# A change to a kernel

A Trainium2 kernel in raw Bass. Each change is traced through the code before it is run; then its result is given, and at the end why.

## The inputs

From the reference program:

~~~python
kernel_name = 'mk_decoder_preln_d2_seqx_r8_9af73f'
~~~

The reference program's inputs, by name, type and shape:

~~~text
x: float32 [64, 64, 128]
ctx_768: float32 [64, 64, 96]
L0_attn_W_in: float32 [512, 128]
L0_attn_conv_w: float32 [256, 1, 4]
L0_attn_conv_b: float32 [256]
L0_attn_W_x: float32 [40, 256]
L0_attn_W_dt: float32 [256, 8]
L0_attn_b_dt: float32 [256]
L0_attn_A_log: float32 [256, 16]
L0_attn_D: float32 [256]
L0_attn_W_out: float32 [128, 256]
L0_xattn_Wq: float32 [128, 128]
L0_xattn_bq: float32 [128]
L0_xattn_Wk: float32 [96, 128]
L0_xattn_bk: float32 [128]
L0_xattn_Wv: float32 [96, 128]
L0_xattn_bv: float32 [128]
L0_xattn_Wo: float32 [128, 128]
L0_xattn_bo: float32 [128]
L0_ffn_Wg: float32 [128, 8]
L0_ffn_W1: float32 [8, 128, 512]
L0_ffn_b1: float32 [8, 512]
L0_ffn_W2: float32 [8, 512, 128]
L0_ffn_b2: float32 [8, 128]
L1_attn_in_proj_weight: float32 [384, 128]
L1_attn_in_proj_bias: float32 [384]
L1_attn_out_proj_weight: float32 [128, 128]
L1_attn_out_proj_bias: float32 [128]
L1_xattn_Wq: float32 [128, 128]
L1_xattn_bq: float32 [128]
L1_xattn_Wk: float32 [96, 128]
L1_xattn_bk: float32 [128]
L1_xattn_Wv: float32 [96, 128]
L1_xattn_bv: float32 [128]
L1_xattn_Wo: float32 [128, 128]
L1_xattn_bo: float32 [128]
L1_ffn_router_w: float32 [8, 128]
L1_ffn_gate_w: float32 [8, 128, 256]
L1_ffn_gate_b: float32 [8, 256]
L1_ffn_up_w: float32 [8, 128, 256]
L1_ffn_up_b: float32 [8, 256]
L1_ffn_down_w: float32 [8, 256, 128]
L1_ffn_down_b: float32 [8, 128]
~~~

## The kernel

This version passes the check below. Parts that the changes do not touch are left out, as marked.

~~~python
import numpy as np
from contextlib import ExitStack
import concourse.bass as bass
from concourse import mybir
BATCH, SEQ, D, DC = 64, 64, 128, 96
TOKENS = BATCH * SEQ
P = 128
GROUP = 512
TILES = GROUP // P
GROUPS = TOKENS // GROUP
EXPERTS = 8
HEADS, HD = 16, 8
# ... lines 13 to 20 left out
    def __init__(self, sem, base=0):
        self.sem, self.base, self.n = sem, base, 0
# ... lines 23 to 34 left out
def bc(ap, axis, n):
    ap = ap.unsqueeze(axis)
    shape = list(ap.shape)
    shape[axis] = n
    return ap.broadcast_to(shape)
def rows(dram, g):
    return dram.rearrange("(n p) d -> p n d", p=P)[:, bass.ds(g * TILES, TILES), :]
class Memory:
# ... lines 43 to 45 left out
    def sb(self, name, shape, dt=F32):
        return self.ctx.enter_context(self.nc.sbuf_tensor(f"{self.prefix}_{name}", shape, dt))
    def ps(self, name, shape):
        return self.ctx.enter_context(self.nc.psum_tensor(f"{self.prefix}_{name}", shape, F32))
    def sem(self, name):
        self.sems.append(self.nc.alloc_semaphore(name=f"{self.prefix}_{name}"))
        return self.sems[-1]
# ... lines 53 to 72 left out
def layer_norm_moments(v, link, ln):
    v.tensor_tensor(ln.sum[:, :], ln.stats[:, :, 1], ln.stats[:, :, 4], ALU.add)
    v.tensor_tensor(ln.diff[:, :], ln.stats[:, :, 1], ln.stats[:, :, 4], ALU.subtract)
# ... lines 76 to 79 left out
def layer_norm_apply(v, x, ln, xn):
    for t in range(TILES):
        ins = v.tensor_scalar(xn[:, t, :], x[:, t, :], ln.mean[:, t:t + 1], ln.rstd[:, t:t + 1],
                              ALU.subtract, ALU.mult)
# ... lines 84 to 87 left out
def everything(t):
    return t[tuple(slice(None) for _ in t.shape)]
def sequence_rows(dram, half, g, n):
    return dram.rearrange("(s t u) d -> u s t d", u=2, t=BATCH // 2)[half, :, bass.ds(g * TILES, n * TILES), :]
def mamba_phase(nc, pre, w, src, x):
    N = 16
    RANK = 8
    TAPS = 4
    EXP_AND_LN = "natural_log_exp_and_others"
    PAD = TAPS - 1
    SEQS = GROUP // SEQ
    XD = 2 * N + RANK
    K = GROUPS * N
    CHUNKS = 4
    PER = N // CHUNKS
    DECAYS, DBXS, STATES, SCALED = 3, 4, 3, 3
    HALF = GROUP // 2
    with ExitStack() as ctx:
        m = Memory(nc, ctx, pre)
        ctx.callback(m.clear)
        ident = m.sb("ident", [P, P])
        w_in_t = m.sb("w_in_t", [D, 4, P])
        w_taps = m.sb("w_taps", [D, TAPS, 2, P])
        conv_b = m.sb("conv_b", [P, 2])
        w_x = m.sb("w_x", [P, 2, XD])
        w_dt = m.sb("w_dt", [RANK, 2, P])
        b_dt = m.sb("b_dt", [P, 2])
        a_neg = m.sb("a_neg", [P, 2, N])
        d_skip = m.sb("d_skip", [P, 2])
        w_out_t = m.sb("w_out_t", [P, 2, D])
# ... lines 118 to 121 left out
        xs = m.sb("xs", [P, 3, 2, GROUP])
# ... lines 123 to 125 left out
        e1 = m.sb("e1", [P, 2, GROUP])
        e1p = m.sb("e1p", [P, 2, GROUP])
        lnv = m.sb("lnv", [P, 2, GROUP])
        relu = m.sb("relu", [P, 2, GROUP])
        dt = m.sb("dt", [P, 2, 2, GROUP])
        u = m.sb("u", [P, 2, 2, GROUP])
        b_sb = m.sb("b_sb", [P, N, GROUP])
        dbx = m.sb("dbx", [P, DBXS, 2, GROUP])
# ... lines 134 to 139 left out
        rows_bc = nc.dram_tensor(f"{pre}_rows_bc", (2, 2 * N, GROUP), F32).ap()
        pA = m.ps("pA", [P, DECAYS, SEQS, SEQ])
        pT = m.ps("pT", [P, 2, 2, 2 * P])
        pY = m.ps("pY", [P, 2, HALF])
# ... lines 144 to 149 stand in the diff
        xd_psum, low_ready, c_psum, c_ready = m.sem("xd_psum"), m.sem("low_ready"), m.sem("c_psum"), m.sem("c_ready")
        bc_ready, bc_out = m.sem("bc_ready"), m.sem("bc_out")
        b_in = [m.sem(f"b_in{i}") for i in range(CHUNKS)]
        dt_psum, abs_ready, relu_ready = m.sem("dt_psum"), m.sem("abs_ready"), m.sem("relu_ready")
        soft_link, ln_ready = m.sem("soft_link"), m.sem("ln_ready")
        err_ready, fix_ready, dt_ready, u_ready = m.sem("err_ready"), m.sem("fix_ready"), m.sem("dt_ready"), m.sem("u_ready")
        da_ready, dbx_ready, scan_done = m.sem("da_ready"), m.sem("dbx_ready"), m.sem("scan_done")
        ta_psum, tb_psum, hc_ready, tb_used = m.sem("ta_psum"), m.sem("tb_psum"), m.sem("hc_ready"), m.sem("tb_used")
# ... lines 158 to 164 stand in the diff
            return slice((0, TILES, 2 * TILES)[part], (TILES, 2 * TILES, LANES)[part])
        def bank(name, g):
            first = {"xT": pM[:, 0, :], "x0": pM[:, 1, :], "x1": pT[:, 0, :, :].rearrange("p a b -> p (a b)"),
                     "xd": pT[:, 1, :, :].rearrange("p a b -> p (a b)"), "dt0": pM[:, 0, :], "dt1": pM[:, 1, :],
                     "c": pY[:, :, :].rearrange("p a b -> p (a b)"),
                     "z0": pT[:, 0, :, :].rearrange("p a b -> p (a b)"),
                     "z1": pT[:, 1, :, :].rearrange("p a b -> p (a b)")}
            side = {"xd": 0, "yB": 1, "dt0": 0, "dt1": 1, "c": 0, "z0": 1, "z1": 0, "xT": 1, "out": 0, "x0": 1, "x1": 0}
            if g == 0 and name in first:
                return first[name]
            if g == 1 and name == "xT":
                return pM[:, 0, :]
            return pM[:, side[name], :]
        @block.sync
        def _(sp):
            def load(g, n, sem):
                sp.dma_start(x[:, g * TILES:(g + n) * TILES, :],
# ... lines 182 to 193 stand in the diff
                sp.dma_start(rows_bc[g % 2], bc_sb[:, :]).then_inc(bc_out, 16)
                sp.wait_ge(bc_out, 16 * (g + 1))
            def load_b(g, i):
                reach(sp, dbx_ready, (g - 1) * N + (i + 1) * PER)
                sp.dma_start(b_sb[:, i * PER:(i + 1) * PER, :],
                             rows_bc[g % 2, i * PER:(i + 1) * PER, :].partition_broadcast(P)).then_inc(b_in[i], 16)
# ... lines 200 to 206 left out
        def _(pool):
# ... lines 208 to 216 left out
            def normalised(g):
                pool.wait_ge(rstd_ready, 3)
                pool.wait_ge(xT_psum, g)
                for t in range(TILES):
                    n = g * TILES + t
                    ins = pool.tensor_scalar(xn[:, t, :], xg(g)[:, t, :], ln.mean[:, n:n + 1], ln.rstd[:, n:n + 1],
                                             ALU.subtract, ALU.mult)
                ins.then_inc(xn_ready, 1)
            def soft_fix(g):
                pool.wait_ge(ln_ready, g + 1)
                pool.wait_ge(err_ready, g + 1)
                pool.tensor_tensor(lnv[:, :, :], lnv[:, :, :], e1[:, :, :], ALU.subtract).then_inc(fix_ready, 1)
            def make_u(g):
                pool.wait_ge(dt_ready, g + 1)
                pool.wait_ge(xs_ready, g + 1)
                pool.tensor_tensor(u[:, g % 2, :, :], dt[:, g % 2, :, :], xs[:, g % 3, :, :],
                                   ALU.mult).then_inc(u_ready, 1)
                pool.wait_ge(u_ready, g + 1)
# ... lines 235 to 238 left out
            def times_b(k):
                g, n = k // N, k % N
                if n % PER == 0:
                    pool.wait_ge(b_in[n // PER], 16 * (g + 1))
                reach(pool, scan_done, 2 * (k - DBXS + 1))
                if n == 12 and g + 1 < GROUPS:
                    pool.wait_ge(err_ready, g + 2)
                pool.tensor_tensor(dbx[:, k % DBXS, :, :], u[:, g % 2, :, :], bc(b_sb[:, n, :], 1, 2),
                                   ALU.mult).then_inc(dbx_ready, 1)
# ... lines 248 to 258 stand in the diff
                    gate(c - 1)
                if n == 13 and c + 1 < GROUPS:
                    soft_fix(c + 1)
                if n == 15 and c + 1 < GROUPS:
                    make_u(c + 1)
            gate(GROUPS - 1)
        @block.vector
        def _(v):
# ... lines 267 to 270 left out
            def layer_norm(part):
# ... lines 272 to 277 left out
                mean_a, mean_b = ln.stats[:, at, 1], ln.stats[:, at, 4]
                v.tensor_tensor(ln.sum[:, at], mean_a, mean_b, ALU.add)
                v.tensor_tensor(ln.diff[:, at], mean_a, mean_b, ALU.subtract)
                link(v.tensor_tensor(ln.m2[:, at], ln.stats[:, at, 2], ln.stats[:, at, 5], ALU.add))
                v.tensor_scalar(ln.mean[:, at], ln.sum[:, at], 0.5, None, ALU.mult)
# ... lines 283 to 288 stand in the diff
                for t in range(TILES):
                    n = g * TILES + t
                    ins = v.tensor_scalar(xn[:, t, :], x[:, n, :], ln.mean[:, n:n + 1], ln.rstd[:, n:n + 1],
                                          ALU.subtract, ALU.mult)
                ins.then_inc(xn_ready, 1)
                v.wait_ge(xn_ready, g + 1)
            def rounding_of_1p(g):
                v.wait_ge(soft_link, 2 * g + 2)
                v.scalar_tensor_tensor(e1[:, :, :], e1p[:, :, :], -1.0, e1[:, :, :], ALU.add,
                                       ALU.subtract).then_inc(err_ready, 1)
            def make_dt(g):
                reach(v, da_ready, 2 * (g - 1) * N)
                reach(v, u_ready, g - 1)
                v.wait_ge(fix_ready, g + 1)
                v.wait_ge(relu_ready, 2 * g + 2)
                v.tensor_tensor(dt[:, g % 2, :, :], lnv[:, :, :], relu[:, :, :], ALU.add).then_inc(dt_ready, 1)
            def scan(k, half):
                v.wait_ge(da_ready, 2 * k + half + 1)
                if half == 0:
                    v.wait_ge(dbx_ready, k + 1)
                    reach(v, ta_psum, k - STATES + 1)
                    reach(v, tb_psum, k - STATES + 1)
                v.tensor_tensor_scan(h[:, k % STATES, half, :],
                                     pA[:, (2 * k + half) % DECAYS, :, :].rearrange("p b t -> p (b t)"),
                                     dbx[:, k % DBXS, half, :], 0.0, ALU.mult, ALU.add).then_inc(scan_done, 1)
# ... lines 314 to 328 left out
            def skip_first(g):
                v.wait_ge(y_psum, (g + 1) * N)
                reach(v, o_psum, g)
                for half in range(2):
                    ins = v.scalar_tensor_tensor(y_sum[:, half, 0:HALF], xs[:, g % 3, half, 0:HALF],
                                                 d_skip[:, half:half + 1], pY[:, half, :], ALU.mult, ALU.add)
                ins.then_inc(ya_used, 1)
            def skip_last(g):
                v.wait_ge(yb_psum, g + 1)
                for half in range(2):
                    ins = v.scalar_tensor_tensor(y_sum[:, half, HALF:GROUP], xs[:, g % 3, half, HALF:GROUP],
                                                 d_skip[:, half:half + 1],
                                                 bank("yB", g)[:, half * HALF:(half + 1) * HALF], ALU.mult, ALU.add)
                ins.then_inc(y_used, 1)
            def residual(g):
                v.wait_ge(o_psum, g + 1)
                v.tensor_tensor(xg(g), bank("out", g).rearrange("p (t d) -> p t d", d=D), xg(g),
# ... lines 346 to 365 stand in the diff
                    skip_first(c - 1)
                if k < K:
                    scan(k, 0)
                    scan(k, 1)
# ... lines 370 to 375 left out
                if c + 1 < GROUPS:
                    if n == 8:
                        rounding_of_1p(c + 1)
                    if n == 12:
                        make_dt(c + 1)
            skip_first(GROUPS - 1)
            skip_last(GROUPS - 1)
            residual(GROUPS - 1)
# ... lines 384 to 392 stand in the diff
                reach(act, z_psum, 2 * g)
                reach(act, xs_psum, 2 * g)
                act.wait_ge(xT_psum, g + 1)
                act.activation(xnT[:, :, PAD:PAD + SEQ], bank("xT", g).rearrange("p (b t) -> p b t", t=SEQ),
# ... lines 397 to 404 left out
            def silu_x(g):
                reach(act, y_used, g - 2)
                reach(act, u_ready, g - 2)
                for half in range(2):
                    act.wait_ge(xs_psum, 2 * g + half + 1)
                    ins = act.activation(xs[:, g % 3, half, :], bank(f"x{half}", g), ACT.Silu,
                                         bias=conv_b[:, half:half + 1])
                ins.then_inc(xs_ready, 1)
            def copy_rows(g):
                act.wait_ge(xd_psum, g + 1)
                reach(act, dt_psum, 2 * g)
# ... lines 416 to 424 left out
                act.wait_ge(c_ready, g + 1)
            def soft_half(g, half):
                reach(act, fix_ready, g)
                reach(act, dt_ready, g)
# ... lines 429 to 439 stand in the diff
                act.wait_ge(soft_link, 2 * g + 2)
                act.activation(lnv[:, :, :], e1p[:, :, :], ACT.Ln).then_inc(ln_ready, 1)
            def decay(k, half):
                g, n = k // N, k % N
                reach(act, scan_done, 2 * k + half - DECAYS + 1)
                act.activation(pA[:, (2 * k + half) % DECAYS, :, 1:SEQ],
                               dt[:, g % 2, half, :].rearrange("p (b t) -> p b t", t=SEQ)[:, :, 1:SEQ],
                               ACT.Exp, scale=a_neg[:, half, n:n + 1]).then_inc(da_ready, 1)
            def scale_c(k, t):
                g, n = k // N, k % N
                if t == 0:
                    act.wait_ge(ta_psum, k + 1)
                    reach(act, y_psum, k - SCALED + 1)
# ... lines 453 to 458 stand in the diff
            soft_half(0, 0)
            soft_half(0, 1)
            soft_exp(0)
            logarithm(0)
            copy_c(0)
            copy_z(0, 0)
            copy_z(0, 1)
            for k in range(K + 2):
                c, n = k // N, k % N
# ... lines 468 to 473 stand in the diff
                if k < K:
                    decay(k, 1)
                if 0 <= k - 2 < K:
                    scale_c(k - 2, 1)
# ... lines 478 to 494 left out
                        logarithm(c + 1)
                    if n == 10:
                        copy_z(c + 1, 1)
                if n == 11 and c + 2 < GROUPS:
# ... lines 499 to 509 stand in the diff
                    ins = pe.transpose(bank("xT", g)[:, t * P:(t + 1) * P], xn[:, t, :], ident[:, :])
                ins.then_inc(xT_psum, 1)
            def project_z(g, half):
                if g == 0:
                    pe.wait_ge(xs_ready, 1)
                    pe.wait_ge(bc_ready, 1)
                elif half == 0:
                    pe.wait_ge(relu_ready, 2 * g + 2)
                else:
                    pe.wait_ge(c_ready, g + 1)
                pe.matmul(bank(f"z{half}", g).rearrange("p (b t) -> p b t", t=SEQ), w_in_t[:, 2 + half, :],
                          xnT[:, :, PAD:PAD + SEQ], start=True, stop=True).then_inc(z_psum, 1)
            def project_x(g, half, taps):
                for tap in taps:
                    if tap == 0:
# ... lines 525 to 530 stand in the diff
                    ins = pe.matmul(bank(f"x{half}", g).rearrange("p (b t) -> p b t", t=SEQ), w_taps[:, tap, half, :],
                                    xnT[:, :, tap:tap + SEQ], start=(tap == 0), stop=(tap == TAPS - 1))
                    if tap == TAPS - 1:
                        ins.then_inc(xs_psum, 1)
            def project_bcdt(g):
                pe.wait_ge(xs_ready, g + 1)
                for half in range(2):
                    ins = pe.matmul(bank("xd", g)[0:XD, :], w_x[:, half, :], xs[:, g % 3, half, :], start=(half == 0),
                                    stop=(half == 1))
                ins.then_inc(xd_psum, 1)
            def project_dt(g, half):
# ... lines 542 to 546 left out
                pe.matmul(bank(f"dt{half}", g), w_dt[:, half, :], dt_low[:, :], start=True, stop=True).then_inc(dt_psum, 1)
            def turn_c(g):
                pe.wait_ge(bc_ready, g + 1)
                if g >= 1:
                    pe.wait_ge(relu_ready, 2 * g + 1)
                for t in range(TILES):
                    ins = pe.matmul(bank("c", g)[:, t * N:(t + 1) * N], bc_sb[:, t * P:(t + 1) * P],
                                    ident[0:2 * N, N:2 * N], start=True, stop=True)
                ins.then_inc(c_psum, 1)
            def turn_last(k):
                pe.wait_ge(scan_done, 2 * k + 2)
                reach(pe, tb_used, k)
                for t in range(2):
                    for half in range(2):
                        ins = pe.transpose(pT[:, 1, t, half * P:(half + 1) * P],
                                           h[:, k % STATES, half, (2 + t) * P:(3 + t) * P], ident[:, :])
                ins.then_inc(tb_psum, 1)
            def turn_first(k):
# ... lines 565 to 568 left out
                for t in range(2):
                    for half in range(2):
                        ins = pe.transpose(pT[:, 0, t, half * P:(half + 1) * P],
                                           h[:, k % STATES, half, t * P:(t + 1) * P], ident[:, :])
                ins.then_inc(ta_psum, 1)
            def add_state(k):
# ... lines 575 to 582 left out
                for t in range(2):
                    for half in range(2):
                        ins = pe.matmul(pY[:, half, t * P:(t + 1) * P], hc[:, k % SCALED, t, half * P:(half + 1) * P],
                                        ident[:, :], start=False, stop=(n == N - 1 and t == 1 and half == 1))
                ins.then_inc(y_psum, 1)
            def turn_sum(g):
                pe.wait_ge(tb_used, (g + 1) * N)
                if g + 2 < GROUPS:
                    pe.wait_ge(xs_ready, g + 3)
# ... lines 592 to 595 left out
                for t in range(2):
                    for half in range(2):
                        ins = pe.transpose(bank("yB", g)[:, half * HALF + t * P:half * HALF + (t + 1) * P],
                                           acc[:, g % 2, t, half * P:(half + 1) * P], ident[:, :])
                ins.then_inc(yb_psum, 1)
            def project_out(g, tiles):
# ... lines 602 to 606 left out
                for t in tiles:
                    for half in range(2):
                        ins = pe.matmul(bank("out", g)[:, t * P:(t + 1) * P], y_sum[:, half, t * P:(t + 1) * P],
                                        w_out_t[:, half, :], start=(half == 0), stop=(half == 1))
# ... lines 611 to 618 stand in the diff
            project_z(0, 0)
            project_z(0, 1)
            turn_c(0)
            turn_x(1)
            project_x(1, 0, range(TAPS))
            project_x(1, 1, range(TAPS))
# ... lines 625 to 675 left out
def sparse_ffn_phase(nc, pre, w, src, dst, gated):
# ... lines 677 to 684 left out
    slots = nc.dram_tensor(f"{pre}_slots", (E * CAP + BLOCK, ROW), F32).ap()
    answers = nc.dram_tensor(f"{pre}_answers", (2 * TOKENS, D), F32).ap()
    with ExitStack() as ctx:
        m = Memory(nc, ctx, pre)
        ctx.callback(m.clear)
        ident = m.sb("ident", [P, P])
# ... lines 691 to 710 left out
        both = m.sb("both", [P, 2, TILES, E], BF16)
# ... lines 712 to 725 left out
        before = m.sb("before", [1, BLOCKS])
# ... lines 727 to 738 left out
        bank = m.ps("bank", [P, 8, GROUP])
# ... lines 740 to 742 left out
        consts, bf_ready, ids_done = m.sem("consts"), m.sem("bf_ready"), m.sem("ids_done")
# ... lines 744 to 760 left out
        NW = 7
# ... lines 762 to 764 left out
        def _(sp):
# ... lines 766 to 770 left out
            for buf, name in ((ident, "ident"), (wr, pre + "_wr"), (rev, "rev"), (tri, "tri"), (region, "region"),
                              (ids, "ids"), (plan, "plan")):
                sp.dma_start(everything(buf), w[name]).then_inc(consts_in, 16)
# ... lines 774 to 783 left out
            for j in range(BLOCKS):
# ... lines 785 to 796 left out
                sp.dma_start(wbuf[:, j % WBUFS, :],
                             w[pre + "_wcat"].rearrange("e p c -> p e c")[:, bass.ds(e, 1), :].rearrange(
# ... lines 799 to 811 left out
        def _(pool):
# ... lines 813 to 823 left out
            pool.wait_ge(consts_in, 16 * NW)
# ... lines 825 to 845 left out
        def _(v):
            link = linker(v, Count(chain, 0))
            def layer_norm(lo, hi):
# ... lines 849 to 852 left out
                v.tensor_tensor(diff[:, lo:hi], stats[:, lo:hi, 1], stats[:, lo:hi, 4], ALU.subtract)
# ... lines 854 to 858 left out
            def normal(g):
                v.wait_ge(rstd_ready, 1 if g == 0 else 2)
                for t in range(TILES):
                    n = g * TILES + t
                    ins = v.tensor_scalar(line[:, g, 0, t, 0:D], x[:, n, :], mean[:, n:n + 1], rstd[:, n:n + 1],
                                          ALU.subtract, ALU.mult)
                ins.then_inc(xn_ready, 1)
            def choose(g):
                v.wait_ge(lg_psum, g + 1)
                lg = bank[:, L0 + g % 2, 0:TPG].rearrange("p (t e) -> p t e", e=E)
                revt = bc(rev[:, :], 1, TILES)
                oh1, oh2 = oh[:, 0, :, :], oh[:, 1, :, :]
                link(v.tensor_reduce(max1[:, :], lg, AX.X, ALU.max))
                link(v.tensor_tensor(lgs[:, g, :, :], lg, bc(max1[:, :], 2, E), ALU.subtract))
                link(v.scalar_tensor_tensor(key1[:, :, :], lgs[:, g, :, :], 0.0, revt, ALU.is_ge, ALU.mult))
                link(v.tensor_reduce(kmax1[:, :], key1[:, :, :], AX.X, ALU.max))
                link(v.tensor_tensor(oh1, key1[:, :, :], bc(kmax1[:, :], 2, E), ALU.is_equal))
                link(v.scalar_tensor_tensor(l2[:, :, :], oh1, -3e38, lgs[:, g, :, :], ALU.mult, ALU.add))
                link(v.tensor_reduce(max2[:, g, :], l2[:, :, :], AX.X, ALU.max))
                link(v.tensor_tensor(key2[:, :, :], l2[:, :, :], bc(max2[:, g, :], 2, E), ALU.is_equal))
                link(v.tensor_tensor(key2[:, :, :], key2[:, :, :], revt, ALU.mult))
                link(v.tensor_reduce(kmax2[:, :], key2[:, :, :], AX.X, ALU.max))
                link(v.tensor_tensor(oh2, key2[:, :, :], bc(kmax2[:, :], 2, E), ALU.is_equal))
# ... lines 882 to 889 left out
            def place(g):
                v.wait_ge(rank_psum, g + 1)
                rank = bank[:, R0 + g % 2, 0:TPG].rearrange("p (t e) -> p t e", e=E)
                link(v.tensor_tensor(full[:, :, :], rank, bc(region[:, :], 1, TILES), ALU.add))
                link(v.tensor_tensor(at[:, :, :, :], oh[:, :, :, :], bc(full[:, :, :], 1, 2), ALU.mult))
# ... lines 895 to 899 left out
            v.wait_ge(consts_in, 16 * NW)
# ... lines 901 to 915 left out
            link(v.tensor_tensor(over[:, :, :], bc(count[:, :], 2, 16), bc(plan[0:1, 0:16], 1, E), ALU.is_gt))
            link(v.tensor_reduce(nblk[:, :], over[:, :, :], AX.X, ALU.add))
            link(v.tensor_tensor(upto[:, :, :], plan[0:1, 16:16 + E * E].rearrange("p (a b) -> p a b", b=E),
                                 bc(nblk[:, :], 1, E), ALU.mult))
            link(v.tensor_reduce(incl[:, :], upto[:, :, :], AX.X, ALU.add))
            turn = plan[0:1, 16 + E * E:16 + E * E + BLOCKS]
            link(v.tensor_tensor(past[:, :, :], bc(turn, 2, E), bc(incl[:, :], 1, BLOCKS), ALU.is_ge))
            link(v.tensor_reduce(which[:, :], past[:, :, :], AX.X, ALU.add))
            link(v.tensor_tensor(past[:, :, :], past[:, :, :], bc(nblk[:, :], 1, BLOCKS), ALU.mult))
            link(v.tensor_reduce(before[:, :], past[:, :, :], AX.X, ALU.add))
            link(v.tensor_tensor(before[:, :], turn, before[:, :], ALU.subtract))
# ... lines 927 to 950 left out
            def answer(j):
                v.wait_ge(y_psum, j + 1)
                reach(v, y_out[j % XBUFS], 16 * SUBS * (j // XBUFS))
                v.tensor_tensor(yblk[:, j % XBUFS, :, :],
                                bank[:, Y0 + j % 2, 0:BLOCK].rearrange("p (s d) -> p s d", d=D),
                                bc(wbuf[:, j % WBUFS, W1 + W2 + MM:WCAT], 1, SUBS), ALU.add).then_inc(y_done, 1)
# ... lines 957 to 975 left out
        def _(act):
# ... lines 977 to 982 left out
            ins = act.activation(e2[:, :], max2[:, :, :].rearrange("p g t -> p (g t)"), ACT.Exp)
            if gated:
                ins = act.activation(ex[:, :, :].rearrange("p n e -> p (n e)"),
                                     lgs[:, :, :, :].rearrange("p g t e -> p (g t e)"), ACT.Exp)
# ... lines 987 to 1010 left out
        def _(pe):
            pe.wait_ge(consts_in, 16 * NW)
            def turn_x(g):
                pe.wait_ge(xn_ready, g + 1)
                reach(pe, xnT_ready, g - 1)
                for t in range(TILES):
                    ins = pe.transpose(bank[:, T0 + g % 2, t * P:(t + 1) * P], line[:, g, 0, t, 0:D], ident[:, :])
# ... lines 1018 to 1025 left out
            def ranks(g):
# ... lines 1027 to 1030 left out
                pe.matmul(out, ones_bf[:, :], bc(carry_bf[:, g % 2, :], 1, TILES), start=False, stop=False)
                for t in range(TILES - 1):
                    ins = pe.matmul(out[:, t + 1:TILES, :], ones_bf[:, :],
                                    bc(both[:, g % 2, t, :], 1, TILES - 1 - t), start=False, stop=(t == TILES - 2))
# ... lines 1035 to 1049 left out
            def turn_block(j):
                pe.wait_ge(xblk_in[j % XBUFS], 16 * (j // XBUFS + 1))
                reach(pe, bT_ready, j - 1)
                for s in range(SUBS):
                    ins = pe.transpose(bank[:, X0 + j % 2, s * P:(s + 1) * P], xblk[:, j % XBUFS, s, 0:D], ident[:, :])
# ... lines 1055 to 1100 left out
def attention_stage(nc, m, pre, w, x, bank, ident, ctxT=None, guarded=False):
# ... lines 1102 to 1134 left out
    if guarded:
# ... lines 1136 to 1144 left out
        alt_dram = nc.dram_tensor(f"{pre}_alt_all", (BATCH, D), F32).ap()
# ... lines 1146 to 1152 left out
    w_in = m.sem("w_in")
    kv_first, kv_rest = m.sem("kv_first"), m.sem("kv_rest")
    consts, setup, bias_psum, bias_ready = m.sem("consts"), m.sem("setup"), m.sem("bias_psum"), m.sem("bias_ready")
# ... lines 1156 to 1164 left out
    names = [(wq, pre + "_wq"), (wk, pre + "_wk"), (wv, pre + "_wv"), (wo, pre + "_wo"),
             (bq, pre + "_bq"), (bk, pre + "_bk"), (mask, "mask"), (bv_col, pre + "_bv_col"), (ident, "ident")]
    if guarded:
        names += [(wv_all, pre + "_wv_all")]
    NW = len(names) + 1
# ... lines 1170 to 1172 left out
    def sync_loads(sp):
        for buf, name in names[0::2]:
            sp.dma_start(everything(buf), w[name]).then_inc(w_in, 16)
# ... lines 1176 to 1190 left out
        for half in range(2):
# ... lines 1192 to 1195 left out
    def pool_start_guarded(pool):
# ... lines 1197 to 1202 left out
        pool.memset(everything(vd), 0.0).then_inc(consts, 1)
# ... lines 1204 to 1215 left out
    def pool_start(pool):
        pool.memset(ln.minus_half[:, :], -0.5).then_inc(consts, 1)
        pool.memset(everything(vd), 0.0).then_inc(consts, 1)
# ... lines 1219 to 1226 left out
    def pool_add_bias(pool, g):
# ... lines 1228 to 1233 left out
        pool.tensor_tensor(xg(g), xg(g), bc(bias[:, :], 1, TILES), ALU.add).then_inc(xb_ready, 1)
# ... lines 1235 to 1239 left out
    def less_max(v, n):
# ... lines 1241 to 1243 left out
        if guarded:
            v.wait_ge(lim_done, n + 1)
            v.scalar_tensor_tensor(out, s, -CLAMP, bc(smax[:, n % 4, :], 2, SEQ), ALU.max,
                                   ALU.subtract).then_inc(s_used, 1)
        else:
            v.wait_ge(max_done, n + 1)
            v.tensor_tensor(out, s, bc(smax[:, n % 4, :], 2, SEQ), ALU.subtract).then_inc(s_used, 1)
# ... lines 1251 to 1253 left out
    def normalise(v, q):
# ... lines 1255 to 1260 left out
        v.tensor_tensor(on[:, g % 2, 2 * k:2 * k + 2, :].rearrange("p t (h d) -> p t h d", d=HD),
                        o[:, :, :, 0:HD], bc(rden[:, :, :], 3, HD), ALU.mult).then_inc(o_used, 1)
    def residual(v, g, link=None):
# ... lines 1264 to 1266 left out
        if guarded:
            link(ins)
            v.wait_ge(mask_ready, 1)
            ins = v.copy_predicated(xg(g).rearrange("p t d -> p (t d)"),
                                    bc(nan_mask[:, 0:1].bitcast(I32)[:, 0], 1, GROUP),
# ... lines 1272 to 1278 left out
    def vector_start(v, link, x_wait):
# ... lines 1280 to 1283 left out
        v.wait_ge(w_in, 16 * NW)
        v.tensor_scalar(bq_scaled[:, :], bq[:, :], SCALE, None, ALU.mult)
        v.tensor_copy(bv_cols[:, :], bc(bv_col[:, 0], 1, P))
        v.tensor_scalar(bk_masked[:, :], mask[:, :], bk[:, 0:1], None, ALU.mult).then_inc(setup, 1)
# ... lines 1288 to 1294 left out
    def small_constants(v):
        v.wait_ge(w_in, 16 * NW)
        v.tensor_scalar(bq_scaled[:, :], bq[:, :], SCALE, None, ALU.mult)
        v.tensor_copy(bv_cols[:, :], bc(bv_col[:, 0], 1, P))
        v.tensor_scalar(bk_masked[:, :], mask[:, :], bk[:, 0:1], None, ALU.mult).then_inc(setup, 1)
    def vector_start_guarded(v, link):
# ... lines 1301 to 1307 left out
        for g in range(GROUPS):
            reach(v, xT_psum, g - 1)
            for t in range(TILES):
                n = g * TILES + t
                ins = v.tensor_scalar(on[:, g % 2, t, :], x[:, n, :], ln.mean[:, n:n + 1], ln.rstd[:, n:n + 1],
                                      ALU.subtract, ALU.mult)
# ... lines 1314 to 1381 left out
    def exponent(act, n):
        if guarded:
            act.wait_ge(s_neg, n + 1)
            act.activation(s_sb[:, n % SLOTS, :], s_sb[:, n % SLOTS, :], ACT.Exp, scale=-1.0).then_inc(exp_done, 1)
        else:
            act.wait_ge(s_used, n + 1)
            act.activation(s_sb[:, n % SLOTS, :], s_sb[:, n % SLOTS, :], ACT.Exp).then_inc(exp_done, 1)
# ... lines 1389 to 1396 left out
    def scalar_start(act):
        for buf, name in names[1::2]:
            act.dma_start(everything(buf), w[name]).then_inc(w_in, 16)
        act.dma_start(bo[:, :], w[pre + "_bo"].partition_broadcast(P)).then_inc(w_in, 16)
    st.scalar_start = scalar_start
    def scalar_first(act):
        act.wait_ge(w_in, 16 * NW)
        act.wait_ge(setup, 1)
# ... lines 1405 to 1411 left out
    def scalar_first_guarded(act):
        act.wait_ge(w_in, 16 * NW)
        act.wait_ge(setup, 1)
# ... lines 1415 to 1460 left out
    def turn_x(pe, g):
        pe.wait_ge(xn_ready, g + 1)
        reach(pe, ot_ready, g - 2)
        for t in range(TILES):
            ins = pe.transpose(pM[:, 0, t * P:(t + 1) * P], xn[:, t, :], ident[:, :])
# ... lines 1466 to 1500 left out
    def turn_weights(pe, n):
        pe.wait_ge(exp_done, n + 1)
        reach(pe, pt_ready, n)
        for k in range(4):
            ins = pe.transpose(pPT[:, k * P:(k + 1) * P], s_sb[:, n % SLOTS, k * P:(k + 1) * P], ident[:, :])
# ... lines 1506 to 1524 left out
    def turn_o(pe, g):
# ... lines 1526 to 1528 left out
        for t in range(TILES):
            ins = pe.transpose(pM[:, 0, t * P:(t + 1) * P], on[:, g % 2, t, :], ident[:, :])
# ... lines 1531 to 1538 left out
    def tensor_start(pe):
        pe.wait_ge(w_in, 16 * NW)
# ... lines 1541 to 1544 left out
        pe.wait_ge(setup, 1)
# ... lines 1546 to 1548 left out
    def tensor_start_guarded(pe):
        pe.wait_ge(w_in, 16 * NW)
        def turned(g):
            pe.wait_ge(xn_ready, g + 1)
            reach(pe, xnT_ready, g - 1)
            for t in range(TILES):
                ins = pe.transpose(bank[:, g % 2, t * P:(t + 1) * P], on[:, g % 2, t, :], ident[:, :])
# ... lines 1556 to 1571 left out
        pe.wait_ge(setup, 1)
# ... lines 1573 to 1587 left out
    def tensor_step(pe, i, others=None):
# ... lines 1589 to 1592 left out
        if i < 2:
            for k in range(3 - i):
                pe.matmul(pPT[:, :], ident[:, :], kT[:, 0, 0, :], start=True, stop=True)
# ... lines 1596 to 1629 left out
def dispatch_stage(nc, m, pre, w, att, x, bank, ident, gated):
# ... lines 1631 to 1634 left out
    slots = nc.dram_tensor(f"{pre}_slots", (E * CAP + BLOCK, ROW), F32).ap()
# ... lines 1636 to 1652 left out
    both = m.sb("both", [P, 2, TILES, E], BF16)
# ... lines 1654 to 1667 left out
    earlier = m.sb("earlier", [1, BLOCKS])
# ... lines 1669 to 1676 left out
    consts_in, consts, bf_ready = m.sem("consts_in"), m.sem("consts"), m.sem("bf_ready")
# ... lines 1678 to 1686 left out
    names = ((wr, pre + "_wr"), (rev, "rev"), (tri, "tri"), (region, "region"), (ids, "ids"), (plan, "plan"))
    NW = len(names)
    xg = att.xg
    def sync_loads(sp):
        for buf, name in names:
            sp.dma_start(everything(buf), w[name]).then_inc(consts_in, 16)
# ... lines 1693 to 1712 left out
    def pool_start(pool):
# ... lines 1714 to 1720 left out
        pool.wait_ge(consts_in, 16 * NW)
    st.pool_start = pool_start
    def pool_normal(pool, g):
# ... lines 1724 to 1729 left out
        for t in range(TILES):
            ins = pool.tensor_scalar(line[:, g % RING, 0, t, 0:D], xg(g)[:, t, :], ln.mean[:, t:t + 1],
                                     ln.rstd[:, t:t + 1], ALU.subtract, ALU.mult)
# ... lines 1733 to 1747 left out
    def vector_start(v):
        v.wait_ge(consts, 6)
        v.wait_ge(consts_in, 16 * NW)
# ... lines 1751 to 1758 left out
    def logits_read(v, link, g):
# ... lines 1760 to 1762 left out
        v.tensor_tensor(lgs[:, g, :, :], lg, bc(max1[:, :], 2, E), ALU.subtract).then_inc(lg_read, 1)
    st.logits_read = logits_read
    def choose(v, link, g):
        revt = bc(rev[:, :], 1, TILES)
# ... lines 1767 to 1770 left out
        link(v.tensor_tensor(oh1, key1[:, :, :], bc(kmax1[:, :], 2, E), ALU.is_equal))
        link(v.scalar_tensor_tensor(l2[:, :, :], oh1, -3e38, lgs[:, g, :, :], ALU.mult, ALU.add))
        link(v.tensor_reduce(max2[:, g, :], l2[:, :, :], AX.X, ALU.max))
        link(v.tensor_tensor(key2[:, :, :], l2[:, :, :], bc(max2[:, g, :], 2, E), ALU.is_equal))
        link(v.tensor_tensor(key2[:, :, :], key2[:, :, :], revt, ALU.mult))
        link(v.tensor_reduce(kmax2[:, :], key2[:, :, :], AX.X, ALU.max))
        link(v.tensor_tensor(oh2, key2[:, :, :], bc(kmax2[:, :], 2, E), ALU.is_equal))
# ... lines 1778 to 1784 left out
    def place(v, link, g):
# ... lines 1786 to 1790 left out
        v.tensor_tensor(full[:, :, :], rank, bc(region[:, :], 1, TILES), ALU.add).then_inc(rank_read, 1)
        v.wait_ge(rank_read, g + 1)
        link(v.tensor_tensor(at[:, :, :, :], oh[:, :, :, :], bc(full[:, :, :], 1, 2), ALU.mult))
# ... lines 1794 to 1796 left out
    def vector_table(v, link):
        v.scalar_tensor_tensor(tail[:, :], region[0:1, :], FAR, count[:, :], ALU.add, ALU.add).then_inc(tail_ready, 1)
        link(v.tensor_tensor(over[:, :, :], bc(count[:, :], 2, 16), bc(plan[0:1, 0:16], 1, E), ALU.is_gt))
        link(v.tensor_reduce(nblk[:, :], over[:, :, :], AX.X, ALU.add))
        link(v.tensor_tensor(upto[:, :, :], plan[0:1, 16:16 + E * E].rearrange("p (a b) -> p a b", b=E),
                             bc(nblk[:, :], 1, E), ALU.mult))
        link(v.tensor_reduce(incl[:, :], upto[:, :, :], AX.X, ALU.add))
        turn = plan[0:1, 16 + E * E:16 + E * E + BLOCKS]
        link(v.tensor_tensor(past[:, :, :], bc(turn, 2, E), bc(incl[:, :], 1, BLOCKS), ALU.is_ge))
        link(v.tensor_reduce(which[:, :], past[:, :, :], AX.X, ALU.add))
        link(v.tensor_tensor(past[:, :, :], past[:, :, :], bc(nblk[:, :], 1, BLOCKS), ALU.mult))
# ... lines 1808 to 1884 left out
    def tensor_start(pe):
        pe.wait_ge(bf_ready, 1)
        pe.wait_ge(consts_in, 16 * NW)
    st.tensor_start = tensor_start
    return st
def expert_stage(nc, m, pre, w, d, x, bank, ident, ya, gated, homes=None):
# ... lines 1891 to 1964 left out
    def answer(v, j):
        v.wait_ge(y_psum, j + 1)
        reach(v, y_out[j % XBUFS], 16 * SUBS * (j // XBUFS))
        v.tensor_tensor(yblk[:, j % XBUFS, :, :],
                        bank[:, Y0 + j % 2, 0:BLOCK].rearrange("p (s d) -> p s d", d=D),
                        bc(wbuf[:, j % WBUFS, W1 + W2 + MM:WCAT], 1, SUBS), ALU.add).then_inc(y_done, 1)
# ... lines 1971 to 1981 left out
    def vector_sum(v, link, g, weight):
# ... lines 1983 to 1989 left out
        xs = x[:, g * TILES:(g + 1) * TILES, :]
        v.tensor_tensor(xs, ya(g)[:, :, 1, :], xs, ALU.add).then_inc(sum_done, 1)
# ... lines 1992 to 2064 left out
def cross_expert_phase(nc, apre, fpre, w, src, dst, ctxT, gated, x=None):
    LAST = STEPS + 14
    guarded = not gated
    with ExitStack() as ctx:
# ... lines 2069 to 2073 left out
        ident = ma.sb("ident", [P, P])
        bank = ma.ps("bank", [P, 8, GROUP])
# ... lines 2076 to 2094 left out
        def _(sp):
# ... lines 2096 to 2120 left out
        def _(pool):
# ... lines 2122 to 2144 left out
        def _(v):
# ... lines 2146 to 2179 left out
        def _(act):
# ... lines 2181 to 2193 left out
        def _(pe):
# ... lines 2195 to 2202 left out
def self_phase(nc, pre, w, src, dst):
    LAST = STEPS + PER + 1
    with ExitStack() as ctx:
# ... lines 2206 to 2208 left out
        ident = m.sb("ident", [P, P])
        bank = m.ps("bank", [P, 8, GROUP])
# ... lines 2211 to 2216 left out
        def _(sp):
# ... lines 2218 to 2233 left out
        def _(pool):
# ... lines 2235 to 2242 left out
        def _(v):
# ... lines 2244 to 2258 left out
        def _(act):
# ... lines 2260 to 2264 left out
        def _(pe):
# ... lines 2266 to 2296 left out
    for pre, n in (("X0", "L0_xattn_"), ("X1", "L1_xattn_")):
# ... lines 2298 to 2338 left out
~~~

## The check

Each version is built for the chip and then run in the instruction-level simulator with its race detector on. The run must end, and the outputs must be finite and agree with the reference within bounds. A version can fail by a data race, a semaphore race, a deadlock, NaN or inf, wrong values, a read of memory that it has not written, or a refusal by the build. The simulator fills memory that was never written with NaN and refuses most reads of bytes that still belong to an earlier tile.

## Change 1, to the kernel above

~~~diff
--- before.py
+++ after.py
@@ -144,6 +144,7 @@
         pM = m.ps("pM", [P, 2, GROUP])
         (w_in, x_first, x_rest, consts, chain, setup, a_exp, a_clear) = [
             m.sem(k) for k in ("w_in", "x_first", "x_rest", "consts", "chain", "setup", "a_exp", "a_clear")]
+        ident_in, taps_in, taps_ready = m.sem("ident_in"), m.sem("taps_in"), m.sem("taps_ready")
         var_ready, rstd_ready, xn_ready = m.sem("var_ready"), m.sem("rstd_ready"), m.sem("xn_ready")
         xT_psum, xnT_ready, z_psum, z_ready = m.sem("xT_psum"), m.sem("xnT_ready"), m.sem("z_psum"), m.sem("z_ready")
         xs_psum, zg_ready, xs_ready = m.sem("xs_psum"), m.sem("zg_ready"), m.sem("xs_ready")
@@ -158,7 +159,7 @@
         y_psum, ya_used, yb_psum, y_used = m.sem("y_psum"), m.sem("ya_used"), m.sem("yb_psum"), m.sem("y_used")
         y_ready, o_psum, o_done = m.sem("y_ready"), m.sem("o_psum"), m.sem("o_done")
         block = ctx.enter_context(nc.Block())
-        NW = 10
+        NW = 7
         def xg(g):
             return x[:, g * TILES:(g + 1) * TILES, :]
         def lanes(part):
@@ -182,12 +183,13 @@
                              src.rearrange("(n p) d -> p n d", p=P)[:, g * TILES:(g + n) * TILES, :]
                              ).then_inc(sem, 16)
             load(0, 1, x_first)
-            for buf, name in ((ident, "ident"), (w_in_t, "w_in_t"), (conv_b, "conv_b"), (w_x, "w_x"),
-                              (w_dt, "w_dt"), (b_dt, "b_dt"), (a_neg, "a_log"), (d_skip, "d_skip"),
-                              (w_out_t, "w_out_t")):
-                sp.dma_start(everything(buf), w[name if name == "ident" else f"{pre}_{name}"]).then_inc(w_in, 16)
             sp.dma_start(conv_w, w[pre + "_conv_w"].rearrange("a b c -> (a b c)").partition_broadcast(P)
-                         ).then_inc(w_in, 16)
+                         ).then_inc(taps_in, 16)
+            sp.dma_start(everything(w_in_t), w[f"{pre}_w_in_t"]).then_inc(taps_in, 16)
+            sp.dma_start(everything(ident), w["ident"]).then_inc(ident_in, 16)
+            for buf, name in ((conv_b, "conv_b"), (a_neg, "a_log"), (w_x, "w_x"), (w_dt, "w_dt"), (b_dt, "b_dt"),
+                              (d_skip, "d_skip"), (w_out_t, "w_out_t")):
+                sp.dma_start(everything(buf), w[f"{pre}_{name}"]).then_inc(w_in, 16)
             load(1, GROUPS - 1, x_rest)
             def send_rows(g):
                 sp.wait_ge(bc_ready, g + 1)
@@ -248,11 +250,12 @@
             rstd(0)
             rstd(1)
             rstd(2)
-            soft_fix(0)
-            make_u(0)
+            pool.wait_ge(b_in[0], 16)
+            pool.wait_ge(dbx_ready, 1)
             for k in range(K):
                 c, n = k // N, k % N
-                times_b(k)
+                if k != 0:
+                    times_b(k)
                 if n == 5 and c + 2 < GROUPS:
                     normalised(c + 2)
                 if n == 8 and c >= 1:
@@ -283,6 +286,24 @@
                 v.tensor_scalar(ln.m2[:, at], ln.m2[:, at], 1.0 / D, LN_EPS, ALU.mult, ALU.add)
                 link(v.scalar_tensor_tensor(ln.dm2[:, at], ln.diff[:, at], 0.25, ln.diff[:, at], ALU.mult, ALU.mult))
                 v.tensor_tensor(ln.var_eps[:, at], ln.m2[:, at], ln.dm2[:, at], ALU.add).then_inc(var_ready, 1)
+            def first_relu(half):
+                v.wait_ge(abs_ready, half + 1)
+                v.tensor_scalar(relu[:, half, :], bank(f"dt{half}", 0), b_dt[:, half:half + 1], 0.0, ALU.add, ALU.max
+                                ).then_inc(relu_ready, 1)
+            def first_1p():
+                v.wait_ge(soft_link, 1)
+                v.tensor_scalar(e1p[:, :, :], e1[:, :, :], 1.0, None, ALU.add).then_inc(soft_link, 1)
+            def first_products():
+                v.wait_ge(ln_ready, 1)
+                v.wait_ge(err_ready, 1)
+                v.tensor_tensor(lnv[:, :, :], lnv[:, :, :], e1[:, :, :], ALU.subtract).then_inc(fix_ready, 1)
+                make_dt(0)
+                v.wait_ge(dt_ready, 1)
+                v.wait_ge(xs_ready, 1)
+                v.tensor_tensor(u[:, 0, :, :], dt[:, 0, :, :], xs[:, 0, :, :], ALU.mult).then_inc(u_ready, 1)
+                v.wait_ge(u_ready, 1)
+                v.wait_ge(b_in[0], 16)
+                v.tensor_tensor(dbx[:, 0, :, :], u[:, 0, :, :], bc(b_sb[:, 0, :], 1, 2), ALU.mult).then_inc(dbx_ready, 1)
             def normalised(g):
                 reach(v, xT_psum, g)
                 v.wait_ge(rstd_ready, g + 1)
@@ -346,20 +367,24 @@
                                 ALU.add).then_inc(o_done, 1)
             layer_norm(0)
             normalised(0)
-            v.wait_ge(w_in, 16 * NW)
+            v.wait_ge(taps_in, 32)
             v.tensor_tensor(w_taps[:, :, :, :], conv_w.rearrange("p (a b c) -> p a b c", a=TAPS, b=2),
-                            bc(w_in_t[:, 0:2, :], 1, TAPS), ALU.mult)
+                            bc(w_in_t[:, 0:2, :], 1, TAPS), ALU.mult).then_inc(taps_ready, 1)
             v.wait_ge(a_exp, 1)
             v.tensor_scalar(a_neg[:, :, :], a_neg[:, :, :], -1.0, None, ALU.mult).then_inc(setup, 1)
             layer_norm(1)
             normalised(1)
             layer_norm(2)
+            v.wait_ge(w_in, 16 * NW)
+            first_relu(0)
+            first_relu(1)
+            first_1p()
             rounding_of_1p(0)
             v.wait_ge(xT_psum, 2)
             v.wait_ge(z_psum, 2)
             v.tensor_copy(xnT[:, :, PAD:PAD + SEQ], bank("xT", 1).rearrange("p (b t) -> p b t", t=SEQ)
                           ).then_inc(xnT_ready, 1)
-            make_dt(0)
+            first_products()
             for k in range(K + 1):
                 c, n = k // N, k % N
                 if n == 2 and c >= 1:
@@ -384,9 +409,6 @@
         @block.scalar
         def _(act):
             act.preload_act_table_set(EXP_AND_LN)
-            act.wait_ge(w_in, 16 * NW)
-            act.activation(a_neg[:, :, :], a_neg[:, :, :], ACT.Exp).then_inc(a_exp, 1)
-            act.wait_ge(setup, 1)
             act.wait_ge(consts, 3)
             act.wait_ge(a_clear, 1)
             def copy_xT(g):
@@ -429,11 +451,15 @@
                 act.wait_ge(dt_psum, 2 * g + half + 1)
                 act.activation(e1[:, half, :], bank(f"dt{half}", g), ACT.Abs, bias=b_dt[:, half:half + 1]
                                ).then_inc(abs_ready, 1)
+                if g == 0:
+                    return
                 act.activation(relu[:, half, :], bank(f"dt{half}", g), ACT.Relu, bias=b_dt[:, half:half + 1]
                                ).then_inc(relu_ready, 1)
             def soft_exp(g):
                 act.wait_ge(abs_ready, 2 * g + 2)
                 act.activation(e1[:, :, :], e1[:, :, :], ACT.Exp, scale=-1.0).then_inc(soft_link, 1)
+                if g == 0:
+                    return
                 act.wait_ge(soft_link, 2 * g + 1)
                 act.activation(e1p[:, :, :], e1[:, :, :], ACT.Identity, bias=1.0).then_inc(soft_link, 1)
             def logarithm(g):
@@ -453,6 +479,8 @@
                 act.activation(hc[:, k % SCALED, t, :], pT[:, 0, t, :], ACT.Identity,
                                scale=cT[:, g % 2, t, n:n + 1]).then_inc(hc_ready, 1)
             copy_xT(0)
+            act.wait_ge(w_in, 16 * NW)
+            act.activation(a_neg[:, :, :], a_neg[:, :, :], ACT.Exp).then_inc(a_exp, 1)
             silu_x(0)
             act.preload_act_table_set(EXP_AND_LN)
             copy_rows(0)
@@ -468,6 +496,8 @@
                 if k < K:
                     if n == 0:
                         act.wait_ge(dt_ready, c + 1)
+                    if k == 0:
+                        act.wait_ge(setup, 1)
                     decay(k, 0)
                 if 0 <= k - 2 < K:
                     scale_c(k - 2, 0)
@@ -499,11 +529,13 @@
                     copy_xT(c + 2)
         @block.tensor
         def _(pe):
-            pe.wait_ge(setup, 1)
+            pe.wait_ge(ident_in, 16)
+            pe.wait_ge(consts, 3)
             def turn_x(g):
                 pe.wait_ge(xn_ready, g + 1)
                 if g == 1:
                     pe.wait_ge(relu_ready, 1)
+                    pe.wait_ge(abs_ready, 1)
                 if g >= 2:
                     pe.wait_ge(z_ready, 2 * (g - 1) + 1)
                 for t in range(TILES):
@@ -525,6 +557,7 @@
                         pe.wait_ge(xnT_ready, g + 1)
                         if g == 1 and half == 0:
                             pe.wait_ge(relu_ready, 2)
+                            pe.wait_ge(abs_ready, 2)
                         if half == 1 and g >= 2:
                             pe.wait_ge(z_ready, 2 * g)
                             reach(pe, o_done, g - 2)
@@ -611,8 +644,10 @@
                 if tiles[-1] == TILES - 1:
                     ins.then_inc(o_psum, 1)
             turn_x(0)
+            pe.wait_ge(taps_ready, 1)
             project_x(0, 0, range(TAPS))
             project_x(0, 1, range(TAPS))
+            pe.wait_ge(w_in, 16 * NW)
             project_bcdt(0)
             project_dt(0, 0)
             project_dt(0, 1)
~~~

### Trace

1. Hunks in order.
- New semaphores `ident_in`, `taps_in`, `taps_ready`, made by `m.sem`. `NW` goes from 10 to 7.
- Sync loads are reordered: `conv_w` and `w_in_t` on `taps_in`, `ident` on `ident_in`, seven others on `w_in`.
- Pool: `soft_fix(0)`, `make_u(0)` and `times_b(0)` go; waits on `b_in[0]` and `dbx_ready` come.
- Vector: new `first_relu`, `first_1p`, `first_products`, touching `relu`, `e1p`, `lnv`, `dt[0]`, `u[0]`, `dbx[0]`; its start is reordered.
- Scalar: the `a_neg` Exp moves after `copy_xT(0)`; at g=0 the Relu and the 1+e step go; the `setup` wait moves to k=0.
- Tensor: the `setup` wait becomes `ident_in`, `consts`, `taps_ready`, `w_in`; `abs_ready` waits are added at g=1.

2. Load counts. The `w_in` loop names conv_b, a_neg, w_x, w_dt, b_dt, d_skip, w_out_t: seven, so 112 = 16*7. `taps_in` gets two DMAs, 32, matching `v.wait_ge(taps_in, 32)`. `ident_in` gets one, 16. Every wait is for the full total, which the Trainium skill's DMA page demands, since a partial count says nothing of landed data.

3. Does each loaded weight have a wait before its first reader?
- `ident`: PE `turn_x(0)` after `ident_in` 16.
- `w_in_t`: vector's w_taps product after `taps_in` 32; PE `project_z` after `taps_ready`, which follows it.
- `w_taps`: `project_x(0,0)` after `pe.wait_ge(taps_ready, 1)`.
- `w_x`, `w_dt`, `w_out_t`: PE waits `w_in` 112 before `project_bcdt(0)`.
- `conv_b`, `b_dt` on scalar: its `w_in` wait stands before `silu_x(0)`; `copy_xT(0)` before it reads PSUM and `xnT` only in the printed part.
- `b_dt`, `d_skip` on vector: `v.wait_ge(w_in, 16 * NW)` precedes `first_relu(0)`.
- `a_neg`: scalar Exp after `w_in`; vector's negation after `a_exp`; `decay(0,0)` after `setup` 1. The k==0 wait sits before the `decay(k, 0)` line.
All closed.

4. Where `conv_w` lives is left out; it is used as an AP and may be a view of another buffer of at least 1024 floats. Could a write now come before the w_taps read? The only SBUF writer newly let past `setup` ahead of that read is `copy_xT(0)`, into `xnT`. The later writes to `xs`, `bc_sb`, `b_sb` and `e1` go through `xs_psum`, hence `taps_ready`. Nothing printed breaks it.

5. Start-up as a graph, looking for a cycle.
- Vector: `layer_norm(0)`, `normalised(0)` gives xn_ready 1, w_taps gives taps_ready 1, then waits `a_exp` 1.
- PE: `turn_x(0)` gives xT_psum 1, then waits taps_ready and xnT_ready 1.
- Scalar: `copy_xT(0)` gives xnT_ready 1, then w_in, Exp, a_exp 1, then `silu_x(0)`.
- Vector resumes: setup, `layer_norm(1)`, `normalised(1)` (xT_psum 1 is there), `layer_norm(2)`, then `first_relu(0)` on abs_ready 1.
- PE: bcdt after xs_ready 1 and w_in; scalar `copy_rows(0)`; PE dt; scalar Abs twice.
No engine waits for something behind its own wait. Pool's `rstd(0..2)` precede its new waits.

6. Softplus for g=0. Scalar Exp takes soft_link to 1; `first_1p` waits 1, writes `e1p`, takes it to 2; `rounding_of_1p(0)` and `logarithm(0)` both wait 2. Could a different increment reach 2? Scalar's next soft_link increment is `soft_exp(1)`, after `logarithm(0)` waited 2. Not possible. Vector's in-place rewrite of `e1` follows its own read of `e1` in `first_1p`, with the soft_link wait between. The RAW on `e1p` is covered by the same wait.

7. `relu_ready` at g=0 is vector's 1 and 2; scalar's third comes in `soft_half(1,0)`, which reaches `dt_ready` 1, and `make_dt(0)` waited `relu_ready` 2. Ordered. Values: (x+b) max 0 equals Relu(x+b); e1+1.0 is the same fp32 sum. Operands: one PSUM tensor, one [P,1] SBUF scalar and an immediate, legal on VectorE.

8. PSUM banks. dt0 is pM[0], dt1 is pM[1].
- `first_relu(0)` may run while scalar's Abs reads pM[1]: different banks. Its own bank was finished by scalar, by `abs_ready` half+1. `first_relu(1)` waits abs_ready 2.
- PE `turn_x(1)` writes pM[0] after relu_ready 1 and abs_ready 1.
- `project_x(1,0)` writes pM[1] after xnT_ready 2, relu_ready 2 and abs_ready 2.
- `project_x(1,1)` writes pM[0], which vector's xnT copy reads: xnT_ready 2 closes it.
- z0, z1, c are in pT and pY, untouched by vector here.
No collision.

9. `first_products`. Waits ln_ready 1 (scalar's Ln needs only soft_link 2) and err_ready 1; writes `lnv`, fix_ready 1. `make_dt(0)` has reach targets at or below zero, then fix_ready 1, relu_ready 2; dt_ready 1 is awaited before u, u_ready 1 before dbx. `b_in[0]` 16 comes from `load_b(0,0)`, whose reach target is -16+4 = -12, after `bc_out` and bc_ready 1 from scalar's `copy_rows(0)`. No dependence on anything behind this wait in vector's queue, so no cycle.
The copy before it needs xT_psum 2 and z_psum 2; PE gets both once relu_ready is 1, already issued.

10. Pool after the removal. For k=1, times_b reads `u[0]` and `b_sb[:,1]`. The removed `u_ready` wait is replaced by `dbx_ready` 1, incremented by a vector op that itself waited u_ready 1. `b_in[0]` is waited directly. So dbx_ready is 1 from vector, then pool makes 2, 3, ...; pool cannot increment before vector. Middle trip k=4: slot 0 again, reach scan_done 2, so both scans have read vector's product; b_in[1] is waited since 4%4==0. Last k=127 is unaffected: total dbx_ready 128, and scan waits k+1.

11. Later users of the moved increments. Scalar `soft_half(1,0)` waits fix_ready 1 and dt_ready 1 before overwriting `e1`, and later `e1p` and `lnv`: vector's reads of these precede those increments. Pool `soft_fix(1)` makes fix_ready 2 after err_ready 2, long after vector's 1. `make_u(1)` makes u_ready 2 after dt_ready 2 from vector. `make_u(2)` rewrites `u[0]` after pool saw dbx_ready 1. `silu_x(3)` reaches u_ready 1 before rewriting `xs[0]`. `project_dt(1)`'s own waits are left out; its counts are unchanged, and relu_ready 2 still implies both Abs reads, since vector waited abs_ready.

12. Weighing. No fault is found. The riskiest new access is pool's read of `u[0]`, written on another engine, closed by `pool.wait_ge(dbx_ready, 1)`; next is PE overwriting pM[0] after vector's relu, closed by `pe.wait_ge(relu_ready, 1)`. What remains is the unseen home of `conv_w` and the unseen lines 208-216, 267-270 and 542-546. The forecast is a pass.

Verdict before the run: it passes the check (chance of passing: 87 in 100).

### Result

The version passed the check.

## Why change 1 passed

A near version failed with a data race:

~~~text
PsumBankConflict: PSUM bank conflict (core 0): Activation READ(M_pM) and the earlier DVE READ(M_pM) both use PSUM bank 6, partitions 0-31, and nothing orders them: the earlier instruction is DVE instruction #65 and engine Activation is only synchronized with DVE instructions through #17.
[cut]
~~~

From that version to this one:

~~~diff
--- before.py
+++ after.py
@@ -288,5 +288,5 @@
                 v.tensor_tensor(ln.var_eps[:, at], ln.m2[:, at], ln.dm2[:, at], ALU.add).then_inc(var_ready, 1)
             def first_relu(half):
-                v.wait_ge(dt_psum, half + 1)
+                v.wait_ge(abs_ready, half + 1)
                 v.tensor_scalar(relu[:, half, :], bank(f"dt{half}", 0), b_dt[:, half:half + 1], 0.0, ALU.add, ALU.max
                                 ).then_inc(relu_ready, 1)
~~~

Change 1 takes the first group's Relu off the scalar engine, where Abs and Relu read `bank(f"dt{half}", 0)` one after the other on one engine, and gives it to the vector engine. Two engines now read one PSUM bank. The rule is on the Trainium skill's PSUM page: two different engines on the same bank and quadrant collide, reads against reads included, and the hardware does not arbitrate. The message names the same kind of pair.

The line that keeps it right is `v.wait_ge(abs_ready, half + 1)` in `first_relu`. `abs_ready` is incremented by the Abs itself, so the vector read starts only when the Abs of that half is complete.

The near version waited on `dt_psum` instead. That shows only that the matmul is done; scalar waits on the same semaphore, so both readers are released together. The message reports Activation READ against DVE READ on bank 6, with Activation synchronised with DVE only through #17 and the conflict at #65. By the printed `m.ps` order pA takes three banks, pT two and pY one, so bank 6 is likely `pM[:, 0, :]`, the home of dt0. The pair is likely the Abs of half 0 and `first_relu(0)`; the message does not name the lines. A run of the near version on a chip: not run.

The trace in hindsight. The forecast was right. Step 8 decided it: "Its own bank was finished by scalar, by `abs_ready` half+1", which is exactly the line that the near version lacked. No step's conclusion is found false; step 3 has one wrong word, since the printed line of `copy_xT` reads PSUM and writes `xnT`, as step 4 says. The counts hold on recount: seven loads give 112, the reach target for `load_b(0,0)` is -12, and K is 128. Step 12 ranked the `u[0]` read as riskiest and did not list the dt banks' two readers; the near run shows that pair was the fragile one. Step 4, on the home of `conv_w`, and step 11, on `project_dt(1)`, rested partly on left-out lines; the pass settles them for this simulator run only.

To carry over. When one of two reads of a PSUM bank and quadrant moves to another engine, check that one of the two reads is ordered behind the other, as here by a wait for a semaphore that the other reader increments, and not only behind the producing matmul.
